# A change to a kernel

A Trainium2 kernel in Tile. Each change is traced through the code before it is run; then its result is given, and at the end why.

## The inputs

From the reference program:

~~~python
kernel_name = 'mk_prb_d1_jaxref_r4_d62a74'
_drawn_inputs = setup_inputs
def setup_inputs(seed: int=0):
    np.random.seed(seed)
    _w = jnp.asarray
    def _L0_attn_setup():
        import jax, jax.numpy as jnp
        import numpy as np
        B, N, D = (4, 1024, 256)
        H, F = (16, 64)
        HD = D // H
        EPS_ATTN = 1e-08
        EPS_LN = 1e-05
        def _layernorm(x, gamma, beta):
            mu = jnp.mean(x, axis=-1, keepdims=True)
            var = jnp.var(x, axis=-1, keepdims=True)
            return (x - mu) * jax.lax.rsqrt(var + EPS_LN) * gamma + beta
        key = jax.random.key(seed)
        ks = jax.random.split(key, 10)
        def kaiming(k, shape):
            fan_in = shape[1]
            return jax.random.normal(k, shape, jnp.float32) * jnp.sqrt(2.0 / fan_in)
        pm = jax.random.normal(ks[0], (H, HD, F), jnp.float32)
        return {'x': jax.random.normal(ks[1], (B, N, D), jnp.float32), 'proj': pm, 'w_qkv': kaiming(ks[2], (3 * D, D)), 'w_out': kaiming(ks[3], (D, D)), 'b_out': jnp.zeros((D,), jnp.float32), 'gamma': jnp.ones((D,), jnp.float32), 'beta': jnp.zeros((D,), jnp.float32), 'w1': kaiming(ks[4], (4 * D, D)), 'b1': jnp.zeros((4 * D,), jnp.float32), 'w2': kaiming(ks[5], (D, 4 * D)), 'b2': jnp.zeros((D,), jnp.float32)}
    _L0_attn_in = _L0_attn_setup()
    def _L0_ffn_setup():
        import jax, jax.numpy as jnp
        import numpy as np
        LN_EPS = 0.001
        EPS = 1e-05
        QB = 128.0
        def ste_round(x):
            return x + jax.lax.stop_gradient(jnp.round(x) - x)
        key = jax.random.key(seed)
        k1, k2 = jax.random.split(key)
        x = jax.random.normal(k1, (4, 2048, 256), dtype=jnp.float32)
        weight = jax.random.normal(k2, (256, 256), dtype=jnp.float32) * 0.02
        ln_gamma = jnp.ones((256,), dtype=jnp.float32)
        ln_beta = jnp.zeros((256,), dtype=jnp.float32)
        return {'x': x, 'weight': weight, 'ln_gamma': ln_gamma, 'ln_beta': ln_beta}
    _L0_ffn_in = _L0_ffn_setup()
    _d = {'L0_attn_x': _L0_attn_in['x'], 'L0_attn_proj': _L0_attn_in['proj'], 'L0_attn_w_qkv': _L0_attn_in['w_qkv'], 'L0_attn_w_out': _L0_attn_in['w_out'], 'L0_attn_b_out': _L0_attn_in['b_out'], 'L0_attn_gamma': _L0_attn_in['gamma'], 'L0_attn_beta': _L0_attn_in['beta'], 'L0_attn_w1': _L0_attn_in['w1'], 'L0_attn_b1': _L0_attn_in['b1'], 'L0_attn_w2': _L0_attn_in['w2'], 'L0_attn_b2': _L0_attn_in['b2'], 'L0_ffn_weight': _L0_ffn_in['weight'], 'L0_ffn_ln_gamma': _L0_ffn_in['ln_gamma'], 'L0_ffn_ln_beta': _L0_ffn_in['ln_beta']}
    _x0 = _d['L0_attn_x']
    _d['L0_attn_x'] = jax.random.normal(jax.random.fold_in(jax.random.key(seed), 1), (8, 2048, 256), dtype=_x0.dtype)
    del _x0
    return _d
def setup_inputs(seed=0):
    import zlib
    import numpy as np
    out = dict(_drawn_inputs(seed))
    spreads = {'L0_attn_b_out': (0.0, 0.1),
     'L0_attn_gamma': (1.0, 0.2),
     'L0_attn_beta': (0.0, 0.1),
     'L0_attn_b1': (0.0, 0.1),
     'L0_attn_b2': (0.0, 0.1),
     'L0_ffn_ln_gamma': (1.0, 0.6),
     'L0_ffn_ln_beta': (0.0, 0.73)}
    factors = {'L0_attn_proj': 8.607}
    for name, (base, spread) in spreads.items():
        noise = np.random.default_rng([zlib.crc32(name.encode()), seed]).standard_normal(out[name].shape)
        drawn = base * np.exp(spread * noise) if base else spread * noise
        out[name] = jnp.asarray(drawn.astype(out[name].dtype))
    for name, factor in factors.items():
        out[name] = (out[name] * factor).astype(out[name].dtype)
    return out
~~~

## The kernel

This version passes the check below.

~~~python
from contextlib import ExitStack
import concourse.bass as bass
import concourse.tile as tile
from concourse import bass_isa, mybir
from concourse._compat import with_exitstack
from concourse.masks import make_identity
F32 = mybir.dt.float32
FR = mybir.dt.float32r
AF = mybir.ActivationFunctionType
ALU = mybir.AluOpType
AX = mybir.AxisListType
P = 128
TB = 512
NT = TB // P
QB = 128.0
EPS_OUTER = 1e-5
EPS_ATTN_LN = 1e-5
EPS_FFN_LN = 1e-3
EPS_ATTN = 1e-8
EPS_QUANT = 1e-5
@with_exitstack
def tile_linear_attention_and_ternary_ffn(
    ctx: ExitStack,
    tc: tile.TileContext,
    x: bass.AP,
    proj: bass.AP,
    w_qkvT: bass.AP,
    w_outT: bass.AP,
    w1T: bass.AP,
    w2T: bass.AP,
    w_ffn: bass.AP,
    b_out: bass.AP,
    gamma: bass.AP,
    beta: bass.AP,
    b2: bass.AP,
    ln_gamma: bass.AP,
    ln_beta: bass.AP,
    gamma_c: bass.AP,
    beta_c: bass.AP,
    b1_c: bass.AP,
    ln_gamma_c: bass.AP,
    ln_beta_c: bass.AP,
    out: bass.AP,
    n_batch: int,
):
    nc = tc.nc
    T, D = x.shape
    H, HD, F = proj.shape
    NC = D // P
    NPAIR = H * F // P
    PPC = NPAIR // NC
    NF = w1T.shape[1] // P
    NB = T // TB
    BPB = NB // n_batch
    HD2 = 2 * HD
    const = ctx.enter_context(tc.tile_pool(name="const", bufs=1))
    small = ctx.enter_context(tc.tile_pool(name="small", bufs=4))
    dram = ctx.enter_context(tc.tile_pool(name="dram", bufs=3, space=bass.MemoryType.DRAM))
    dram1 = ctx.enter_context(tc.tile_pool(name="dram1", bufs=1, space=bass.MemoryType.DRAM))
    psum = ctx.enter_context(tc.tile_pool(name="psum", bufs=8, space=bass.MemoryType.PSUM))
    def bank(name):
        return psum.tile([P, TB], F32, tag="ps", name=name)
    x_v = x.rearrange("(n p t) d -> n p t d", p=P, t=NT)
    out_v = out.rearrange("(n p t) d -> n p t d", p=P, t=NT)
    def f32(t):
        return t.bitcast(F32)
    ident = const.tile([P, P], F32, name="ident")
    make_identity(nc, ident)
    nhalf = const.tile([P, NT], F32, name="nhalf")
    nc.vector.memset(nhalf, -0.5)
    eps_attn = const.tile([P, 1], F32, name="eps_attn")
    nc.vector.memset(eps_attn, EPS_ATTN)
    wq_s = const.tile([P, 2, NC, D], FR, name="wq_s")
    w1_s = const.tile([P, 2, NC, NF * P], FR, name="w1_s")
    w2_s = const.tile([P, 2, NF, D], FR, name="w2_s")
    wo_s = const.tile([P, NC, D], F32, name="wo_s")
    phi = const.tile([3 * HD2, NPAIR, P], FR, name="phi")
    mv1 = const.tile([P, NB, NT, 2], F32, name="mv1")
    rs1 = const.tile([P, NB, NT], F32, name="rs1")
    mv2 = const.tile([P, NB, NT, 2], F32, name="mv2")
    rs2 = const.tile([P, NB, NT], F32, name="rs2")
    kv_d = dram1.tile([n_batch, P, NPAIR, 2, HD2], F32, name="kv_d")
    g_c = const.tile([P, NC], F32, name="g_c")
    be_c = const.tile([P, NC], F32, name="be_c")
    b1_s = const.tile([P, NF], F32, name="b1_s")
    s_c = const.tile([P, NC], F32, name="s_c")
    o_c = const.tile([P, NC], F32, name="o_c")
    out_scale = const.tile([P, 1], F32, name="out_scale")
    wt = const.tile([P, NC, D], FR, name="wt")
    bo_r = const.tile([P, D], F32, name="bo_r")
    g_r = const.tile([P, D], F32, name="g_r")
    be_r = const.tile([P, D], F32, name="be_r")
    bb2_r = const.tile([P, D], F32, name="bb2_r")
    def row(r):
        return r.unsqueeze(1).to_broadcast([P, NT, D])
    def moments(src, mv, ts):
        st = small.tile([P, NT, 6], F32, tag="st", name="st", bufs=6)
        for t in ts:
            nc.vector.bn_stats(st[:, t, :], src[:, t, :])
        for t in ts:
            nc.vector.bn_aggr(mv[:, t, :], st[:, t, :])
    def scales(mv, rs, eps):
        nc.gpsimd.tensor_scalar(rs, mv[:, :, 1], eps, None, ALU.add)
        nc.gpsimd.tensor_tensor(rs, rs, nhalf, ALU.pow)
        nc.gpsimd.tensor_scalar(mv[:, :, 0], mv[:, :, 0], -1.0, None, ALU.mult)
    def normalize(eng, dst, src, mv, rs, ts):
        for t in ts:
            eng.tensor_scalar(
                dst[:, t, :], src[:, t, :], mv[:, t, 0:1], rs[:, t : t + 1], ALU.add, ALU.mult
            )
    def product(ps, lhs, rhs, start, stop):
        nc.tensor.matmul(ps, lhs[0], rhs[0], start=start, stop=False)
        nc.tensor.matmul(ps, lhs[0], rhs[1], start=False, stop=False)
        nc.tensor.matmul(ps, lhs[1], rhs[0], start=False, stop=stop)
    def transposed(src, c, name):
        ps = bank(name)
        for t in range(NT):
            nc.tensor.transpose(ps[:, t * P : (t + 1) * P], src[:, t, c * P : (c + 1) * P], ident)
        return ps
    def high(hi, ps):
        nc.scalar.copy(hi, ps)
    def low(lo, ps, hi):
        nc.vector.tensor_tensor(lo, ps, f32(hi), ALU.subtract)
    class Plan:
        def __init__(self):
            self.steps = []
        def at(self, time, step, *args):
            self.steps.append((time, len(self.steps), step, args))
        def run(self):
            for _, _, step, args in sorted(self.steps, key=lambda s: s[:2]):
                step(*args)
    def split_transposed(plan, pool, src, tag, name, times):
        xT = [None] * NC
        hold = {}
        def turn(c):
            xT[c] = pool.tile([P, 2, TB], FR, tag=tag, name=f"{name}_{c}")
            hold[c] = transposed(src(), c, f"ps_{name}_{c}")
            high(xT[c][:, 0, :], hold[c])
        for c in range(NC):
            plan.at(times[c][0], turn, c)
            plan.at(times[c][1], lambda c=c: low(xT[c][:, 1, :], hold.pop(c), xT[c][:, 0, :]))
        return xT
    def stacked(plan, pool, w, xT, tag, name, times):
        S = [None] * NC
        hold = {}
        def project(o):
            ps = bank(f"ps_{name}_{o}")
            os = slice(o * P, (o + 1) * P)
            for c in range(NC):
                product(
                    ps, (w[:, 0, c, os], w[:, 1, c, os]), (xT[c][:, 0, :], xT[c][:, 1, :]),
                    c == 0, c == NC - 1,
                )
            s = pool.tile([P, 2, TB], FR, tag=tag + "s", name=f"{name}s_{o}")
            high(s[:, 0, :], ps)
            hold[o] = ps, s
        def stack(o):
            ps, s = hold.pop(o)
            low(s[:, 1, :], ps, s[:, 0, :])
            d = dram.tile([2, P, TB], F32, tag=tag + "d", name=f"{name}d_{o}")
            nc.sync.dma_start(out=d.rearrange("s p n -> p s n"), in_=f32(s))
            S[o] = pool.tile([3 * HD2, PPC, TB], FR, tag=tag + "S", name=f"{name}S_{o}")
            for q, part in enumerate((0, 1, 0)):
                nc.sync.dma_start(
                    out=f32(S[o][q * HD2 : (q + 1) * HD2]),
                    in_=d[part].rearrange("(j p) n -> p j n", p=HD2),
                )
        for o in range(NC):
            plan.at(times[o][0], project, o)
            plan.at(times[o][1], stack, o)
        return S
    def features(plan, pool, make, keep, time, lag):
        hold = []
        def exponential():
            ps = make()
            e = pool.tile([P, TB], F32, tag="e", name="e", bufs=3)
            nc.scalar.activation(e, ps, AF.Relu, scale=-1.0)
            nc.scalar.activation(e, e, AF.Exp, scale=-1.0)
            hold.append((ps, e))
        def join():
            ps, e = hold.pop()
            nc.vector.scalar_tensor_tensor(keep(), ps, 0.0, e, ALU.max, ALU.add)
        plan.at(time, exponential)
        plan.at(time + lag, join)
    def cast(eng, dst, src):
        eng.tensor_scalar(dst, src, 1.0, 0.0, ALU.mult, ALU.add)
    with ExitStack() as first:
        pa = first.enter_context(tc.tile_pool(name="pa", bufs=2))
        pa1 = first.enter_context(tc.tile_pool(name="pa1", bufs=1))
        lg_r = pa1.tile([P, D], F32, name="lg_r")
        lb_r = pa1.tile([P, D], F32, name="lb_r")
        far_b = pa1.tile([P, NB], F32, name="far_b")
        v1 = []
        for i in range(2):
            v = pa1.tile([P, NT, H, 2, HD], F32, name=f"v1_{i}")
            nc.gpsimd.memset(v[:, :, :, 1, :].rearrange("p t h d -> p (t h) d"), 1.0)
            v1.append(v)
        kv_b = []
        for n in range(2):
            t = pa1.tile([P, NPAIR, 2, HD2], F32, name=f"kv_b{n}")
            nc.gpsimd.memset(t, 0.0)
            kv_b.append(t)
        xs = {}
        def load_a(i):
            xs[i] = pa.tile([P, NT, D], F32, tag="x", name=f"xa_{i}", bufs=3)
            nc.sync.dma_start(out=xs[i], in_=x_v[i])
        load_a(0)
        wk_s = pa1.tile([P, 2, NC, D], FR, name="wk_s")
        wv_s = pa1.tile([P, 2, NC, D], FR, name="wv_s")
        wqkv_v = w_qkvT.rearrange("(c p) o -> p c o", p=P)
        def weight(src, name):
            w = pa.tile([P, NC, D], F32, tag="w", name=name)
            nc.sync.dma_start(out=w, in_=src)
            return w
        def split_weight(dst, w):
            nc.vector.tensor_copy(dst[:, 0], w)
            nc.vector.tensor_tensor(dst[:, 1], w, f32(dst[:, 0]), ALU.subtract)
        wk_f = weight(wqkv_v[:, :, D : 2 * D], "wk_f")
        wv_f = weight(wqkv_v[:, :, 2 * D :], "wv_f")
        load_a(1)
        ph = pa1.tile([3 * HD2, NPAIR, P], F32, name="ph")
        nc.gpsimd.memset(ph, 0.0)
        proj_v = proj.rearrange("(r g) d f -> g d r f", g=2)
        for q in range(3):
            for g in range(2):
                nc.scalar.dma_start(
                    out=ph[q * HD2 + g * HD : q * HD2 + (g + 1) * HD, :, g * F : (g + 1) * F],
                    in_=proj_v[g],
                )
        for tile_, src in ((lg_r, ln_gamma), (lb_r, ln_beta)):
            nc.gpsimd.dma_start(out=tile_, in_=src.to_broadcast([P, D]))
        nc.gpsimd.dma_start(out=wo_s, in_=w_outT.rearrange("(c p) o -> p c o", p=P))
        for tile_, src in ((bo_r, b_out), (g_r, gamma), (be_r, beta), (bb2_r, b2)):
            nc.gpsimd.dma_start(out=tile_, in_=src.to_broadcast([P, D]))
        for tile_, src in (
            (g_c, gamma_c), (be_c, beta_c), (b1_s, b1_c), (s_c, ln_gamma_c), (o_c, ln_beta_c)
        ):
            nc.gpsimd.dma_start(out=tile_, in_=src)
        def first_weights():
            split_weight(wk_s, wk_f)
            split_weight(wv_s, wv_f)
            nc.vector.tensor_copy(phi, ph)
            nc.vector.tensor_tensor(
                phi[2 * HD2 :], ph[2 * HD2 :], f32(phi[2 * HD2 :]), ALU.subtract
            )
        w1_v = w1T.rearrange("(c p) o -> p c o", p=P)
        w2_v = w2T.rearrange("(c p) o -> p c o", p=P)
        NQ = NF * P // D
        def first_layer(q):
            cols = slice(q * D, (q + 1) * D)
            w = weight(w1_v[:, :, cols], f"w1_{q}")
            ps = bank(f"psb1_{q}")
            for f in range(D // P):
                for c in range(NC):
                    nc.tensor.matmul(
                        ps[:, f : f + 1], w[:, c, f * P : (f + 1) * P], be_c[:, c : c + 1],
                        start=(c == 0), stop=(c == NC - 1),
                    )
            fs = slice(q * D // P, (q + 1) * D // P)
            nc.vector.tensor_tensor(b1_s[:, fs], ps[:, : D // P], b1_s[:, fs], ALU.add)
            for c in range(NC):
                nc.vector.tensor_scalar(
                    w[:, c, :], w[:, c, :], g_c[:, c : c + 1], None, ALU.mult
                )
            nc.vector.tensor_copy(w1_s[:, 0, :, cols], w)
            nc.vector.tensor_tensor(
                w1_s[:, 1, :, cols], w, f32(w1_s[:, 0, :, cols]), ALU.subtract
            )
        def second_layer(q):
            rows = slice(q * NC, (q + 1) * NC)
            w = weight(w2_v[:, rows, :], f"w2_{q}")
            nc.vector.tensor_copy(w2_s[:, 0, rows, :], w)
            nc.vector.tensor_tensor(
                w2_s[:, 1, rows, :], w, f32(w2_s[:, 0, rows, :]), ALU.subtract
            )
        mean_w = const.tile([P, 1], F32, name="mean_w")
        def ternary():
            w = weight(w_ffn.rearrange("(c p) o -> p c o", p=P), "wf")
            mag = small.tile([P, 1], F32, tag="s1", name="mag")
            nc.vector.tensor_reduce(mag, w, AX.XY, ALU.add, apply_absolute_value=True)
            mag_all = const.tile([P, 1], F32, name="mag_all")
            nc.gpsimd.partition_all_reduce(mag_all, mag, P, bass_isa.ReduceOp.add)
            nc.vector.tensor_scalar(mean_w, mag_all, 1.0 / (D * D), None, ALU.mult)
            inv_w = small.tile([P, 1], F32, tag="s2", name="inv_w")
            nc.vector.tensor_scalar(inv_w, mean_w, EPS_QUANT, None, ALU.add)
            nc.vector.reciprocal(inv_w, inv_w)
            under = pa.tile([P, NC, D], F32, tag="w", name="under")
            nc.vector.tensor_scalar(under, w, inv_w, -0.5, ALU.mult, ALU.is_lt)
            nc.vector.tensor_scalar(w, w, inv_w, 0.5, ALU.mult, ALU.is_gt)
            nc.vector.tensor_tensor(wt, w, under, ALU.subtract)
        xns, xhs, Ts, Ss, kfs, pskv, acc = {}, {}, {}, {}, {}, {}, {}
        def norms_a(plan, i):
            def begin():
                xns[i] = pa.tile([P, NT, D], F32, tag="xn", name=f"xna_{i}")
            mv, rs = mv1[:, i], rs1[:, i]
            for t in range(NT):
                plan.at(2.0 + 0.5 * t, lambda t=t: moments(xs[i], mv, [t]))
            plan.at(4.1, scales, mv, rs, EPS_OUTER)
            plan.at(5.2, begin)
            for t in range(NT):
                plan.at(
                    5.3 + 0.5 * t, lambda t=t: normalize(nc.gpsimd, xns[i], xs[i], mv, rs, [t])
                )
                plan.at(7.5 + 0.9 * t, lambda t=t: moments(xns[i], mv2[:, i], [t]))
            plan.at(10.9, scales, mv2[:, i], rs2[:, i], EPS_FFN_LN)
            plan.at(10.9, xs.pop, i)
        def scaled(plan, i):
            def begin():
                xhs[i] = pa.tile([P, NT, D], F32, tag="xh", name=f"xha_{i}")
                normalize(nc.gpsimd, xhs[i], xns[i], mv2[:, i], rs2[:, i], range(NT))
            plan.at(0.1, begin)
            plan.at(
                7.6, lambda: nc.gpsimd.tensor_tensor(xhs[i], xhs[i], row(lg_r), ALU.mult)
            )
            plan.at(
                9.9, lambda: nc.gpsimd.tensor_tensor(xhs[i], xhs[i], row(lb_r), ALU.add)
            )
        def largest(plan, i):
            plan.at(
                1.7,
                lambda: nc.vector.tensor_reduce(
                    far_b[:, i : i + 1], xhs.pop(i), AX.XY, ALU.max, apply_absolute_value=True
                ),
            )
        def keys_and_values(plan, i):
            xT = split_transposed(
                plan, pa, lambda: xns[i], "xT", f"xTa_{i}", ((0.0, 0.8), (0.5, 1.3))
            )
            Ss[i] = stacked(plan, pa, wk_s, xT, "k", f"k_{i}", ((2.4, 4.3), (4.3, 6.2)))
            v = v1[i % 2]
            def values(t0):
                ps = bank(f"psv_{i}_{t0}")
                for t in range(t0, t0 + 2):
                    ts = slice(t * P, (t + 1) * P)
                    for c in range(NC):
                        product(
                            ps[:, (t - t0) * D : (t - t0 + 1) * D],
                            (xT[c][:, 0, ts], xT[c][:, 1, ts]), (wv_s[:, 0, c, :], wv_s[:, 1, c, :]),
                            c == 0, c == NC - 1,
                        )
                nc.scalar.copy(
                    v[:, t0 : t0 + 2, :, 0, :],
                    ps.rearrange("p (t h d) -> p t h d", t=2, h=H),
                )
            plan.at(6.2, values, 0)
            plan.at(8.0, values, 2)
            plan.at(9.0, xns.pop, i)
        def key_features(plan, i):
            kfs[i] = {}
            for n in range(NC * NT):
                A, t = divmod(n, NT)
                def make(A=A, t=t):
                    ps = bank(f"pskf_{i}_{t}_{A}")
                    for j in range(PPC):
                        nc.tensor.matmul(
                            ps[:, j * P : (j + 1) * P], Ss[i][A][:, j, t * P : (t + 1) * P],
                            phi[:, A * PPC + j, :], start=True, stop=True,
                        )
                    return ps
                def keep(A=A, t=t):
                    f = pa.tile([P, TB], F32, tag="kf", name=f"kf_{i}_{A}_{t}", bufs=12)
                    kfs[i][A, t] = f
                    return f
                features(plan, pa, make, keep, 0.9 + 1.35 * n, 1.6)
            plan.at(10.4, Ss.pop, i)
        W = NC * 2 * F
        def kv_sum(i, A):
            if A == 0:
                pskv[i] = bank(f"pskv_{i}")
            ps, v = pskv[i], v1[i % 2]
            for g in range(2):
                for t in range(NT):
                    for j in range(PPC):
                        nc.tensor.matmul(
                            ps[j * HD2 : (j + 1) * HD2, (A * 2 + g) * F : (A * 2 + g + 1) * F],
                            v[:, t, (A * PPC + j) * 2 + g].rearrange("p s d -> p (s d)"),
                            kfs[i][A, t][:, j * P + g * F : j * P + (g + 1) * F],
                            start=(t == 0), stop=(t == NT - 1),
                        )
        def kv_keep(i):
            b = i // BPB
            ps = pskv.pop(i)
            kfs.pop(i)
            if i % BPB == 0:
                acc[b] = pa.tile([P, W], F32, tag="acc", name=f"acc_{b}")
                nc.vector.tensor_copy(acc[b], ps[:, :W])
            else:
                nc.vector.tensor_tensor(acc[b], ps[:, :W], acc[b], ALU.add)
        def kv_turn(b):
            a = acc.pop(b)
            ps = bank(f"psT_kv_{b}")
            for A in range(NC):
                nc.tensor.transpose(ps[:, A * P : (A + 1) * P], a[:, A * P : (A + 1) * P], ident)
            pv = ps[:, : NC * P].rearrange("p (r s d) -> p r s d", s=2, d=HD)
            for g in range(2):
                rows, cols = slice(g * F, (g + 1) * F), slice(g * HD, (g + 1) * HD)
                nc.scalar.copy(kv_b[b % 2][rows, :, :, cols], pv[rows])
            nc.sync.dma_start(out=kv_d[b], in_=kv_b[b % 2])
        for n in range(-2, NB + 1):
            plan = Plan()
            if n >= 0 and n + 3 < NB or n == -1:
                plan.at(0.0, load_a, n + 3)
            if 0 <= n + 2 < NB:
                norms_a(plan, n + 2)
            if 0 <= n + 1 < NB:
                scaled(plan, n + 1)
                keys_and_values(plan, n + 1)
            if 0 <= n < NB:
                largest(plan, n)
                key_features(plan, n)
                plan.at(9.5, kv_sum, n, 0)
            if 0 <= n - 1:
                plan.at(1.2, kv_sum, n - 1, 1)
                plan.at(2.2, kv_keep, n - 1)
                if n % BPB == 0:
                    plan.at(3.0, kv_turn, n // BPB - 1)
            if n == -2:
                plan.at(4.0, first_weights)
            if n == 1:
                plan.at(6.0, ternary)
                plan.at(
                    11.0, lambda: nc.gpsimd.tensor_tensor(bb2_r, bb2_r, be_r, ALU.add)
                )
            if n == 2:
                plan.at(6.0, lambda: split_weight(wq_s, weight(wqkv_v[:, :, :D], "wq_f")))
            if 3 <= n < 3 + NQ:
                plan.at(6.0, first_layer, n - 3)
            if 3 + NQ <= n < 3 + NQ + NF // NC:
                plan.at(6.0, second_layer, n - 3 - NQ)
            plan.run()
        far = small.tile([P, 1], F32, tag="s3", name="far")
        nc.vector.tensor_reduce(far, far_b, AX.X, ALU.max)
        far_all = const.tile([P, 1], F32, name="far_all")
        nc.gpsimd.partition_all_reduce(far_all, far, P, bass_isa.ReduceOp.max)
        inv_far = small.tile([P, 1], F32, tag="s4", name="inv_far")
        nc.vector.reciprocal(inv_far, far_all)
        nc.vector.tensor_scalar(s_c, s_c, QB, inv_far, ALU.mult, ALU.mult)
        nc.vector.tensor_scalar(o_c, o_c, QB, inv_far, ALU.mult, ALU.mult)
        nc.vector.tensor_scalar(out_scale, far_all, mean_w, 1.0 / QB, ALU.mult, ALU.mult)
    pb = ctx.enter_context(tc.tile_pool(name="pb", bufs=2))
    xs, xns, kvs, Ss, aTs, r1s, x1s, x1Ts, hTs, r2s = ({} for _ in range(10))
    def token_pair(ps):
        return ps.rearrange("p (t d) -> p t d", t=2)
    def load_b(i):
        xs[i] = pb.tile([P, NT, D], F32, tag="x", name=f"xb_{i}", bufs=3)
        nc.sync.dma_start(out=xs[i], in_=x_v[i])
    def load_kv(b):
        kvs[b] = pb.tile([P, NPAIR, 2, HD2], F32, tag="kv", name=f"kvb_{b}")
        nc.sync.dma_start(out=kvs[b], in_=kv_d[b])
    def queries(plan, i):
        def begin():
            xns[i] = pb.tile([P, NT, D], F32, tag="xn", name=f"xnb_{i}")
            normalize(nc.gpsimd, xns[i], xs[i], mv1[:, i], rs1[:, i], range(NT))
        plan.at(10.0, begin)
        xT = split_transposed(
            plan, pb, lambda: xns[i], "xT", f"xTb_{i}", ((13.3, 14.2), (13.7, 14.5))
        )
        Ss[i] = stacked(plan, pb, wq_s, xT, "q", f"q_{i}", ((21.1, 22.6), (22.4, 24.2)))
    def second_branch(plan, i):
        hold = {}
        xq = [None] * NC
        def begin():
            hold["xh"] = pb.tile([P, NT, D], F32, tag="xh", name=f"xhb_{i}", bufs=1)
            normalize(nc.gpsimd, hold["xh"], xns[i], mv2[:, i], rs2[:, i], range(NT))
            nc.gpsimd.tensor_tensor(xns[i], xns[i], row(bo_r), ALU.add)
            nc.gpsimd.tensor_tensor(xs[i], xs[i], row(be_r), ALU.add)
        def turn(c):
            a = pb.tile([P, TB], F32, tag="h", name=f"xqa_{i}_{c}")
            nc.scalar.activation(
                a, transposed(hold["xh"], c, f"psTq_{i}_{c}"), AF.Identity,
                bias=o_c[:, c : c + 1], scale=s_c[:, c : c + 1],
            )
            hold[c] = a
        def clip(c):
            a = hold[c]
            nc.vector.tensor_scalar(a, a, QB - EPS_QUANT, -QB + EPS_QUANT, ALU.min, ALU.max)
            xq[c] = pb.tile([P, 2, TB], FR, tag="xq", name=f"xq_{i}_{c}")
            nc.scalar.copy(xq[c][:, 0, :], a)
        def rest(c):
            a = hold.pop(c)
            nc.vector.tensor_tensor(xq[c][:, 1, :], a, f32(xq[c][:, 0, :]), ALU.subtract)
        def multiply(t0):
            ps = bank(f"psy_{i}_{t0}")
            for t in range(t0, t0 + 2):
                for c in range(NC):
                    for h in range(2):
                        nc.tensor.matmul(
                            ps[:, (t - t0) * D : (t - t0 + 1) * D],
                            xq[c][:, h, t * P : (t + 1) * P], wt[:, c, :],
                            start=(c == 0 and h == 0), stop=(c == NC - 1 and h == 1),
                        )
            hold["y", t0] = ps
        def add(t0):
            nc.vector.scalar_tensor_tensor(
                xs[i][:, t0 : t0 + 2, :], token_pair(hold.pop(("y", t0))), out_scale,
                xs[i][:, t0 : t0 + 2, :], ALU.mult, ALU.add,
            )
        plan.at(0.2, begin)
        for c in range(NC):
            plan.at(14.1 + 0.4 * c, turn, c)
            plan.at((16.7, 17.0)[c], clip, c)
            plan.at((17.6, 21.4)[c], rest, c)
        for t0 in range(0, NT, 2):
            plan.at(23.7 + 0.9 * t0 / 2, multiply, t0)
            plan.at(26.6 + 0.9 * t0 / 2, add, t0)
    def attention(plan, i):
        kv = kvs[i // BPB]
        aT = aTs[i] = [None] * NC
        hold = {}
        for c in range(NC):
            for j in range(PPC):
                def make(c=c, j=j):
                    ps = bank(f"psqf_{i}_{c}_{j}")
                    nc.tensor.matmul(
                        ps, phi[:, c * PPC + j, :], Ss[i][c][:, j, :], start=True, stop=True
                    )
                    return ps
                def keep(c=c, j=j):
                    f = pb.tile([P, TB], F32, tag="qf", name=f"qf_{i}_{c}_{j}", bufs=8)
                    hold[c, j] = f
                    return f
                features(plan, pb, make, keep, 1.5 + 1.05 * (c * PPC + j), 1.6)
            def attend(c=c):
                both = []
                for s in (1, 0):
                    ps = bank(f"psa_{i}_{c}_{s}")
                    for j in range(PPC):
                        nc.tensor.matmul(
                            ps[j * HD2 : (j + 1) * HD2, :], kv[:, c * PPC + j, s, :],
                            hold[c, j], start=True, stop=True,
                        )
                    both.append(ps)
                hold[c] = both
            def invert(c=c):
                den, num = hold[c]
                z = pb.tile([P, TB], F32, tag="z", name=f"z_{i}_{c}")
                nc.scalar.activation(z, den, AF.Ln, bias=eps_attn)
                nc.scalar.activation(z, z, AF.Exp, scale=-1.0)
                hold[c] = den, num, z
            def divide(c=c):
                den, num, z = hold.pop(c)
                u = pb.tile([P, TB], F32, tag="u", name=f"u_{i}_{c}")
                nc.vector.scalar_tensor_tensor(u, den, EPS_ATTN, z, ALU.add, ALU.mult)
                nc.vector.scalar_tensor_tensor(u, u, 2.0, z, ALU.subtract, ALU.mult)
                aT[c] = pb.tile([P, TB], F32, tag="aT", name=f"aT_{i}_{c}")
                nc.vector.tensor_tensor(aT[c], num, u, ALU.mult)
            plan.at(7.5 + 4.1 * c, attend)
            plan.at((9.9, 12.5)[c], invert)
            plan.at((11.4, 14.0)[c], divide)
        plan.at(1.4, nc.scalar.preload_act_table_set, "natural_log_exp_and_others")
        plan.at(20.0, nc.scalar.preload_act_table_set, "gelu_and_others")
        plan.at(14.9, Ss.pop, i)
    def out_proj(plan, i):
        hold = {}
        def multiply(t0):
            if t0 == 0:
                r1s[i] = pb.tile([P, NT, D], F32, tag="xh", name=f"r1_{i}", bufs=1)
                hold["mv"] = small.tile([P, NT, 2], F32, tag="mv", name=f"mvo_{i}")
                hold["rs"] = small.tile([P, NT], F32, tag="rs", name=f"rso_{i}")
            ps = bank(f"pso_{i}_{t0}")
            for t in range(t0, t0 + 2):
                for c in range(NC):
                    nc.tensor.matmul(
                        ps[:, (t - t0) * D : (t - t0 + 1) * D],
                        aTs[i][c][:, t * P : (t + 1) * P], wo_s[:, c, :],
                        start=(c == 0), stop=(c == NC - 1),
                    )
            hold[t0] = ps
        def add(t0):
            nc.vector.tensor_tensor(
                r1s[i][:, t0 : t0 + 2, :], xns[i][:, t0 : t0 + 2, :], token_pair(hold.pop(t0)),
                ALU.subtract,
            )
            moments(r1s[i], hold["mv"], (t0, t0 + 1))
        def norm():
            normalize(nc.vector, r1s[i], r1s[i], hold["mv"], hold["rs"], range(NT))
        def residual():
            x1s[i] = pb.tile([P, NT, D], F32, tag="x1", name=f"x1_{i}", bufs=1)
            r1 = r1s.pop(i)
            nc.gpsimd.tensor_tensor(x1s[i], r1, row(g_r), ALU.mult)
            nc.gpsimd.tensor_tensor(x1s[i], x1s[i], row(bb2_r), ALU.add)
        for t0 in range(0, NT, 2):
            plan.at(16.4 + 1.7 * t0 / 2, multiply, t0)
            plan.at(18.3 + 1.7 * t0 / 2, add, t0)
        plan.at(20.1, aTs.pop, i)
        plan.at(20.9, lambda: scales(hold["mv"], hold["rs"], EPS_ATTN_LN))
        plan.at(22.8, norm)
        x1Ts[i] = split_transposed(
            plan, pb, lambda: r1s[i], "xT", f"x1T_{i}", ((25.2, 26.1), (25.6, 26.5))
        )
        plan.at(36.3, residual)
    def ff_in(plan, i):
        hT = hTs[i] = [None] * NF
        hold = {}
        def multiply(f):
            x1T = x1Ts[i]
            ps = bank(f"psh_{i}_{f}")
            fs = slice(f * P, (f + 1) * P)
            for c in range(NC):
                product(
                    ps, (w1_s[:, 0, c, fs], w1_s[:, 1, c, fs]), (x1T[c][:, 0, :], x1T[c][:, 1, :]),
                    c == 0, c == NC - 1,
                )
            h = pb.tile([P, TB], F32, tag="h", name=f"h_{i}_{f}")
            nc.scalar.activation(h, ps, AF.Gelu, bias=b1_s[:, f : f + 1])
            hT[f] = pb.tile([P, 2, TB], FR, tag="hT", name=f"hT_{i}_{f}", bufs=NF)
            cast(nc.gpsimd, hT[f][:, 0, :], h)
            hold[f] = h
        def rest(f):
            nc.vector.tensor_tensor(
                hT[f][:, 1, :], hold.pop(f), f32(hT[f][:, 0, :]), ALU.subtract
            )
        for f in range(NF):
            plan.at(26.8 + 1.3 * f, multiply, f)
            plan.at(29.3 + 1.3 * f, rest, f)
        plan.at(36.2, x1Ts.pop, i)
    def ff_out(plan, i):
        hold = {}
        def multiply(t, f):
            t0 = t - t % 2
            if f == 0 and t == t0:
                hold[t0] = bank(f"psf_{i}_{t0}")
            ts = slice(t * P, (t + 1) * P)
            hT = hTs[i][f]
            product(
                hold[t0][:, (t - t0) * D : (t - t0 + 1) * D], (hT[:, 0, ts], hT[:, 1, ts]),
                (w2_s[:, 0, f, :], w2_s[:, 1, f, :]), f == 0, f == NF - 1,
            )
        def add(t0):
            if t0 == 0:
                r2s[i] = pb.tile([P, NT, D], F32, tag="r2", name=f"r2_{i}", bufs=1)
                hold["mv"] = small.tile([P, NT, 2], F32, tag="mv", name=f"mvf_{i}")
                hold["rs"] = small.tile([P, NT], F32, tag="rs", name=f"rsf_{i}")
            nc.vector.tensor_tensor(
                r2s[i][:, t0 : t0 + 2, :], token_pair(hold.pop(t0)), x1s[i][:, t0 : t0 + 2, :],
                ALU.add,
            )
            moments(r2s[i], hold["mv"], (t0, t0 + 1))
        def norm():
            scales(hold["mv"], hold["rs"], EPS_ATTN_LN)
        def last(ts):
            r2, mv, rs = r2s[i], hold["mv"], hold["rs"]
            for t in ts:
                nc.vector.scalar_tensor_tensor(
                    r2[:, t, :], r2[:, t, :], mv[:, t, 0:1], g_r, ALU.add, ALU.mult
                )
            for t in ts:
                nc.vector.scalar_tensor_tensor(
                    r2[:, t, :], r2[:, t, :], rs[:, t : t + 1], xs[i][:, t, :], ALU.mult, ALU.add
                )
        def store():
            nc.sync.dma_start(out=out_v[i], in_=r2s.pop(i))
            xs.pop(i)
        for t in range(NT):
            for f in range(NF):
                k = t * NF + f
                plan.at(0.47 * k + (3.7 if k >= 24 else 0) + (3.5 if k >= 28 else 0), multiply, t, f)
        plan.at(8.0, add, 0)
        plan.at(28.4, add, 2)
        plan.at(24.2, hTs.pop, i)
        plan.at(29.0, norm)
        for t0 in range(0, NT, 2):
            plan.at(31.4 + 2.0 * t0 / 2, last, (t0, t0 + 1))
        plan.at(34.0, store)
    load_b(0)
    for i in range(-1, NB + 1):
        plan = Plan()
        if i + 2 < NB:
            plan.at(34.5, load_b, i + 2) if i >= 0 else plan.at(0.0, load_b, 1)
        if 0 <= i + 1 < NB:
            queries(plan, i + 1)
            if (i + 1) % BPB == 0:
                plan.at(30.0, load_kv, (i + 1) // BPB)
        if 0 <= i < NB:
            attention(plan, i)
            second_branch(plan, i)
            out_proj(plan, i)
            ff_in(plan, i)
        if 0 <= i - 1:
            ff_out(plan, i - 1)
        plan.run()
def kernel(**inputs):
    import numpy as np
    import concourse.bacc as bacc
    from concourse.bass_utils import run_bass_kernel_spmd
    given = {k: np.asarray(v) for k, v in inputs.items()}
    a = {k[len("L0_attn_") :]: v for k, v in given.items() if k.startswith("L0_attn_")}
    f = {k[len("L0_ffn_") :]: v for k, v in given.items() if k.startswith("L0_ffn_")}
    shape = a["x"].shape
    def row(v):
        return v.reshape(1, -1)
    def column(v):
        return v.reshape(-1, 128).T
    laid_out = {
        "x": a["x"].reshape(-1, shape[-1]),
        "proj": a["proj"],
        "w_qkvT": a["w_qkv"].T,
        "w_outT": a["w_out"].T,
        "w1T": a["w1"].T,
        "w2T": a["w2"].T,
        "w_ffn": f["weight"],
        "b_out": row(a["b_out"]),
        "gamma": row(a["gamma"]),
        "beta": row(a["beta"]),
        "b2": row(a["b2"]),
        "ln_gamma": row(f["ln_gamma"]),
        "ln_beta": row(f["ln_beta"]),
        "gamma_c": column(a["gamma"]),
        "beta_c": column(a["beta"]),
        "b1_c": column(a["b1"]),
        "ln_gamma_c": column(f["ln_gamma"]),
        "ln_beta_c": column(f["ln_beta"]),
    }
    nc = bacc.Bacc("TRN2", target_bir_lowering=False, num_devices=1)
    arrays, args = {}, []
    for name, v in laid_out.items():
        arrays[f"in_{name}"] = np.ascontiguousarray(v)
        args.append(nc.dram_tensor(f"in_{name}", v.shape, F32, kind="ExternalInput").ap())
    args.append(nc.dram_tensor("out_0", laid_out["x"].shape, F32, kind="ExternalOutput").ap())
    with tile.TileContext(nc, schedule_with_timeline_sim=True) as tc:
        with tc.manual_schedule():
            tile_linear_attention_and_ternary_ffn(tc, *args, n_batch=shape[0])
    r = run_bass_kernel_spmd(nc, [arrays], core_ids=[0])
    return r.results[0]["out_0"].reshape(shape)
~~~

## The check

Each version is built for the chip and then run in the instruction-level simulator with its race detector on. The run must end, and the outputs must be finite and agree with the reference within bounds. A version can fail by a data race, a semaphore race, a deadlock, NaN or inf, wrong values, a read of memory that it has not written, or a refusal by the build. The simulator fills memory that was never written with NaN and refuses most reads of bytes that still belong to an earlier tile. Tile gives a tile its slot at its first write; tiles of one tag take their slots in the order in which the code first writes them, while other ready work may be reordered; a deadlock over slots is found when the kernel is built. The race detector takes semaphore waits and drains, with what follows from them, as order. Queue order serves between TensorE's matmuls and transposes, except in the row-tile case below; on another engine it does not order a compute instruction's write after an earlier compute instruction's read, whatever the distance. It also counts as data races, when nothing orders them, two engines on one PSUM bank and 32-partition quadrant, reads included; two matmuls from different row tiles of one tiling mode into one bank and quadrant; and two Pool instructions in which different Q7 cores both read or both write the same 16 partitions, the cores being counted from each operand's start partition. A wait on an engine's compute instruction covers its earlier compute instructions. Most reads of SBUF or PSUM bytes last written under another tensor's name are refused, padding included.

## Change 1, to the kernel above

~~~diff
--- before.py
+++ after.py
@@ -246,9 +246,8 @@
         w1_v = w1T.rearrange("(c p) o -> p c o", p=P)
         w2_v = w2T.rearrange("(c p) o -> p c o", p=P)
         NQ = NF * P // D
-        def first_layer(q):
+        def first_layer(q, w):
             cols = slice(q * D, (q + 1) * D)
-            w = weight(w1_v[:, :, cols], f"w1_{q}")
             ps = bank(f"psb1_{q}")
             for f in range(D // P):
                 for c in range(NC):
@@ -266,16 +265,14 @@
             nc.vector.tensor_tensor(
                 w1_s[:, 1, :, cols], w, f32(w1_s[:, 0, :, cols]), ALU.subtract
             )
-        def second_layer(q):
+        def second_layer(q, w):
             rows = slice(q * NC, (q + 1) * NC)
-            w = weight(w2_v[:, rows, :], f"w2_{q}")
             nc.vector.tensor_copy(w2_s[:, 0, rows, :], w)
             nc.vector.tensor_tensor(
                 w2_s[:, 1, rows, :], w, f32(w2_s[:, 0, rows, :]), ALU.subtract
             )
         mean_w = const.tile([P, 1], F32, name="mean_w")
-        def ternary():
-            w = weight(w_ffn.rearrange("(c p) o -> p c o", p=P), "wf")
+        def ternary(w):
             mag = small.tile([P, 1], F32, tag="s1", name="mag")
             nc.vector.tensor_reduce(mag, w, AX.XY, ALU.add, apply_absolute_value=True)
             mag_all = const.tile([P, 1], F32, name="mag_all")
@@ -293,15 +290,16 @@
             def begin():
                 xns[i] = pa.tile([P, NT, D], F32, tag="xn", name=f"xna_{i}")
             mv, rs = mv1[:, i], rs1[:, i]
-            for t in range(NT):
-                plan.at(2.0 + 0.5 * t, lambda t=t: moments(xs[i], mv, [t]))
+            for t in range(0, NT, 2):
+                plan.at(2.0 + 0.5 * t, lambda t=t: moments(xs[i], mv, (t, t + 1)))
             plan.at(4.1, scales, mv, rs, EPS_OUTER)
             plan.at(5.2, begin)
             for t in range(NT):
                 plan.at(
                     5.3 + 0.5 * t, lambda t=t: normalize(nc.gpsimd, xns[i], xs[i], mv, rs, [t])
                 )
-                plan.at(7.5 + 0.9 * t, lambda t=t: moments(xns[i], mv2[:, i], [t]))
+            for t in range(0, NT, 2):
+                plan.at(7.5 + 0.9 * t, lambda t=t: moments(xns[i], mv2[:, i], (t, t + 1)))
             plan.at(10.9, scales, mv2[:, i], rs2[:, i], EPS_FFN_LN)
             plan.at(10.9, xs.pop, i)
         def scaled(plan, i):
@@ -396,6 +394,18 @@
                 rows, cols = slice(g * F, (g + 1) * F), slice(g * HD, (g + 1) * HD)
                 nc.scalar.copy(kv_b[b % 2][rows, :, :, cols], pv[rows])
             nc.sync.dma_start(out=kv_d[b], in_=kv_b[b % 2])
+        later = [
+            [ternary, w_ffn.rearrange("(c p) o -> p c o", p=P), "wf"],
+            [lambda w: split_weight(wq_s, w), wqkv_v[:, :, :D], "wq_f"],
+        ]
+        for q in range(NQ):
+            later.append(
+                [lambda w, q=q: first_layer(q, w), w1_v[:, :, q * D : (q + 1) * D], f"w1_{q}"]
+            )
+        for q in range(NF // NC):
+            later.append(
+                [lambda w, q=q: second_layer(q, w), w2_v[:, q * NC : (q + 1) * NC, :], f"w2_{q}"]
+            )
         for n in range(-2, NB + 1):
             plan = Plan()
             if n >= 0 and n + 3 < NB or n == -1:
@@ -410,23 +420,20 @@
                 key_features(plan, n)
                 plan.at(9.5, kv_sum, n, 0)
             if 0 <= n - 1:
-                plan.at(1.2, kv_sum, n - 1, 1)
-                plan.at(2.2, kv_keep, n - 1)
+                plan.at(3.8, kv_sum, n - 1, 1)
+                plan.at(5.2, kv_keep, n - 1)
                 if n % BPB == 0:
-                    plan.at(3.0, kv_turn, n // BPB - 1)
+                    plan.at(6.1, kv_turn, n // BPB - 1)
             if n == -2:
-                plan.at(4.0, first_weights)
+                plan.at(11.5, first_weights)
             if n == 1:
-                plan.at(6.0, ternary)
                 plan.at(
                     11.0, lambda: nc.gpsimd.tensor_tensor(bb2_r, bb2_r, be_r, ALU.add)
                 )
-            if n == 2:
-                plan.at(6.0, lambda: split_weight(wq_s, weight(wqkv_v[:, :, :D], "wq_f")))
-            if 3 <= n < 3 + NQ:
-                plan.at(6.0, first_layer, n - 3)
-            if 3 + NQ <= n < 3 + NQ + NF // NC:
-                plan.at(6.0, second_layer, n - 3 - NQ)
+            if 0 <= n < len(later):
+                plan.at(5.0, lambda n=n: later[n].append(weight(later[n][1], later[n][2])))
+            if 0 <= n - 1 < len(later):
+                plan.at(6.5, lambda n=n: later[n - 1][0](later[n - 1][3]))
             plan.run()
         far = small.tile([P, 1], F32, tag="s3", name="far")
         nc.vector.tensor_reduce(far, far_b, AX.X, ALU.max)
~~~

### Trace

**1. The hunks, in order.**
- `first_layer`, `second_layer` and `ternary` receive `w` as an argument instead of calling `weight(...)`. This concerns pool `pa`, tag `"w"`, which has no `bufs` override, so the pool's `bufs=2` holds.
- `norms_a` takes moments over token pairs. It touches `st`, `mv1` and `mv2`.
- `later` is a list of ten entries: callable, DRAM view, name.
- `kv_sum(n-1, 1)` moves from 1.2 to 3.8, `kv_keep` from 2.2 to 5.2, `kv_turn` from 3.0 to 6.1. They touch `pskv`, `v1`, `kf`, `acc` and `kv_b`.
- `first_weights` moves from 4.0 to 11.5 in trip -2.
- Weight loads go to 5.0 of trip n, their use to 6.5 of trip n+1.

**2. Shapes.** T = 8·2048 = 16384, so NB = 32 and BPB = 4. D = 256, NC = 2, NPAIR = 8, PPC = 4, NF = 8, NQ = 4. `later` has 2 + 4 + 4 = 10 entries. Loads occur in n = 0..9 and uses in n = 1..10. The guard `0 <= n - 1 < len(later)` matches. Each entry gets its fourth element by `append` one trip before `later[n - 1][3]` reads it, so the indexing is sound. The lambdas bind `n=n` and `q=q`, so no late binding arises.

**3. Moments in pairs.** In trip n, block n+2: `moments(xs[i], mv, (t, t + 1))` runs at 2.0 with t = 0, 1 and at 3.0 with t = 2, 3; `scales` follows at 4.1. For the second norm, `normalize` runs at 5.3, 5.8, 6.3, 6.8 and the pairs at 7.5 and 9.3, with `scales` at 10.9. All four rows are written before `scales` reads them. Each `st` tile has two of its four rows written, and `bn_aggr` reads only those two. `xns[n+2]` is not popped until trip n+1 at 9.0. Nothing unwritten is read.

**4. `first_weights` at 11.5.** Its first consumer is `project(0)` in trip -1 at 2.4, which reads `wk_s`. Trip -2 is issued completely before trip -1, so the write is recorded first and the dependency is tracked. `phi` is first read in trip 0. `wk_f` and `wv_f` stay in the two `"w"` slots until 11.5 of trip -2; the next `"w"` tile, `wf`, is loaded in trip 0. No conflict there.

**5. Does the later `kv_sum` lose its sources?** `v1[(n-1) % 2]` is the buffer that `values` of block n+1 overwrites at 6.2 and 8.0; `kv_sum(n-1, 1)` now reads it at 3.8, still earlier. `kf` has 12 slots. Block n-1 makes eight tiles, and by 3.8 of trip n only the join at 2.5 has made one more. The next block's tiles 0 to 3 take slots of the block two back, already consumed. `kfs.pop` at 5.2 comes after the sum.

**6. Can `pskv` starve PSUM?** It is opened at 9.5 and now held to 5.2 of the next trip. Banks requested in between: `pskf` at 10.35, two turns at 0.0 and 0.5, `pskf` at 0.9 and 2.25, `project(0)` at 2.4, `pskf` at 3.6, `project(1)` at 4.3, `pskf` at 4.95. Seven other banks rotate; each of the early ones has its readers at least a step earlier. Even if `project(1)` had to take the slot of `pskv`, the releasing `kv_keep` needs only `kv_sum` at 3.8, which precedes `project(1)` on TensorE. Vector work before 5.2 reads `project(0)` and earlier banks. No cycle.

**7. `kv_turn` at 6.1.** For n = 4 it pops `acc[0]`, whose last addition is `kv_keep(3)` at 5.2 in the same trip. For n = 32 it pops `acc[7]` after `kv_keep(31)`. `load_kv` belongs to the second phase. The order holds.

**8. Tag `"w"` through the first trips.** Trip 0 at 5.0: `weight(...)` loads `wf`; slot 0, say. Trip 1 at 5.0: `weight(...)` loads `wq_f`; slot 1. Trip 1 at 6.5: `ternary(w)` runs with `wf`. Inside it stands

`under = pa.tile([P, NC, D], F32, tag="w", name="under")`

followed by `nc.vector.tensor_scalar(under, w, inv_w, -0.5, ALU.mult, ALU.is_lt)`. This is the first write of a third tile of the tag. Is either slot free by then?

**9. Slot 0.** `wf` is an input of that same instruction, is then rewritten in place by the `is_gt` line, and is read last by `nc.vector.tensor_tensor(wt, w, under, ALU.subtract)`. That last reader needs `under`. Slot 0 therefore cannot be released before `under` has been written.

**10. Slot 1.** `wq_f` has one set of readers: `split_weight(wq_s, w)`, two VectorE instructions issued in trip 2 at 6.5. They come after the write of `under` on the same engine's queue. ScalarE and VectorE queues are strict FIFO by the Trainium skill's page on PSUM, so with the written order kept, `under` waits for an instruction behind it. Before the change `wq_f` was loaded in trip 2, and only `wf` and `under` were live together, so two slots sufficed.

**11. Could reordering save it?** `split_weight` writes `wq_s` in `const`, needs no `"w"` slot and depends only on its load. A scheduler free to move it ahead of `under` would break the circle. The kernel, however, is traced inside `with tc.manual_schedule():`, and the `Plan` times exist to fix the issue order. The body of `manual_schedule` is not printed. By its name the order stays as written, and then the wait is circular.

**12. Remaining trips of the tag.** From n = 2 onward a load at 5.0 and the use of the previous weight at 6.5 need two slots only, and the entry before that was consumed a trip earlier. `first_layer` and `second_layer` allocate no further `"w"` tile. The fault is confined to trip 1.

**13. Weighing.** Values, orders and PSUM use hold in all the moved pieces. The one fault is three live tiles under a two-slot tag, `wf`, `wq_f` and `under`, met when the build assigns slots. It is certain if the written order is kept, and avoidable only if later VectorE work may overtake. The forecast is a deadlock over slots found at build; the residual chance of a pass rests on reordering.

Verdict before the run: it deadlocks (chance of passing: 13 in 100).

### Result

The version deadlocked.

~~~text
DeadlockException: Deadlock detected!
Tile e_752 (needed by I-753, InstActivation from kernel.py::177) is waiting for a slot of tag 'e' (without tag= or offset=, a tile's tag is its name) of pool 'pa' (bufs=3); all of that tag's slots are held by e_660, e_699, e_728.
Tile under_710 (needed by I-711, InstTensorScalarPtr from kernel.py::285) is waiting for a slot of tag 'w' of pool 'pa' (bufs=2); all of that tag's slots are held by wf_399, wq_f_663.
Tile k_2S_1_675 (needed by I-676, InstDMACopy from kernel.py::164) is waiting for a slot of tag 'kS' of pool 'pa' (bufs=2); all of that tag's slots are held by k_1S_1_409, k_2S_0_642.
If the tiles on a line above must be live at the same time, raise bufs= for their tag or give some of them another tag.
  line 727, in kernel: with tile.TileContext(nc, schedule_with_timeline_sim=True) as tc:
~~~

## Trying a fix

Steps 8 to 10 found it: `under_710` lacks a slot of tag `w` (`bufs=2`), held by `wf_399` and `wq_f_663`. The `e` and `kS` lines likely follow from stalled VectorE. Repair needs a third buffer; `wt`, written here anyway, supplies it without space or moved loads.

~~~diff
--- before.py
+++ after.py
@@ -282,8 +282,7 @@
             nc.vector.tensor_scalar(inv_w, mean_w, EPS_QUANT, None, ALU.add)
             nc.vector.reciprocal(inv_w, inv_w)
-            under = pa.tile([P, NC, D], F32, tag="w", name="under")
-            nc.vector.tensor_scalar(under, w, inv_w, -0.5, ALU.mult, ALU.is_lt)
+            nc.vector.tensor_scalar(wt, w, inv_w, -0.5, ALU.mult, ALU.is_lt)
             nc.vector.tensor_scalar(w, w, inv_w, 0.5, ALU.mult, ALU.is_gt)
-            nc.vector.tensor_tensor(wt, w, under, ALU.subtract)
+            nc.vector.tensor_tensor(wt, w, f32(wt), ALU.subtract)
         xns, xhs, Ts, Ss, kfs, pskv, acc = {}, {}, {}, {}, {}, {}, {}
         def norms_a(plan, i):
~~~

`ternary` now asks for no slot of tag `w`; only the current and the next weight remain live, which two slots hold. The masks are exactly 0 or 1 in `wt`, and the final subtraction reads and writes matching elements, giving -1, 0 or 1. No space is added. The risks are a refusal of the in-place bitcast and a PSUM or ordering fault in the moved steps that the deadlock hid; both look small. Chance of passing: 88 in 100.

The patched version passed the check.

The run confirms that `ternary` works without a tag `w` slot and that writing `wt` in place builds and gives right values; the patched version was not run on a chip. The patch cures the fault and adds no order beyond the data's own. It gives up neither an overlap nor a part of the change, and no other consumer of a tag `w` weight in the printed code takes a scratch tile from that tag. A third buffer was not the only repair: loading `wq_f` after `ternary`, as before the change, would also end the wait. No run tested the moved hunks one by one.

## Why change 1 failed

A consumer that takes a scratch tile from its input's own tag needs a slot that neither that input nor a later step's input holds, because a slot is taken at the first write, as the check's text says.

In the passing kernel the `under` line was safe because `wq_f` was loaded in trip 2, after `ternary`, so only two tiles of the tag were live.

On a chip. The build stops while the instructions are being ordered, so no program exists and nothing reaches a chip.

The trace in hindsight. The forecast was right, and for the real cause. Steps 8 to 10 decided it, and they hold.

Recounted: ten entries in `later`, loads in trips 0 to 9, uses in 1 to 10. Nine banks are requested between `pskv` at 9.5 and 5.2 of the next trip, with `project(1)` the eighth.

Step 11 rested on the unprinted body of `manual_schedule`, read by its name. The result settles that doubt for this build: `split_weight` did not overtake `under`. The trace did not foresee the `e` and `kS` lines, which likely only follow. It named no second fault, and the patched version, with all the moved pieces kept, passed.

To carry over. When a load is moved further ahead of its use, recount the live tiles of its tag at every step in between, including any scratch tile that the consumer itself takes from the same tag, against `bufs`.
